# A change to a kernel

A Trainium2 kernel in raw Bass. Each change is traced through the code before it is run; then its result is given, and at the end why.

## The inputs

The reference program's inputs, by name, type and shape:

~~~text
x: float32 [12500, 48]
src: int32 [200000]
dst: int32 [200000]
edge_attr_32: float32 [200000, 32]
edge_attr_48: float32 [200000, 48]
L0_gnn_W1: float32 [128, 128]
L0_gnn_b1: float32 [128]
L0_gnn_W2: float32 [128, 48]
L0_gnn_b2: float32 [48]
L1_gnn_eps: float32 [1]
~~~

## The kernel

This version passes the check below. Parts that the changes do not touch are left out, as marked.

~~~python
from contextlib import ExitStack
import concourse.bass as bass
from concourse import mybir
F32 = mybir.dt.float32
I32 = mybir.dt.int32
U32 = mybir.dt.uint32
ALU = mybir.AluOpType
ACT = mybir.ActivationFunctionType
AX = mybir.AxisListType
N = 12500
D = 48
DE = 32
H = 128
E = 200000
P = 128
TILES = 4
# ... lines 17 to 39 stand in the diff
        def sb(name, shape, dt=F32):
            return ctx.enter_context(nc.sbuf_tensor(name, shape, dt))
        def pb(name, shape, dt=F32):
            return ctx.enter_context(nc.psum_tensor(name, shape, dt))
        def sem(name):
            return ctx.enter_context(nc.semaphore(name))
        def sems(name, n):
            return [sem(f"{name}{k}") for k in range(n)]
        x1_dram = nc.dram_tensor("x1_dram", (N, D), F32, kind="Internal").ap()
        table = [nc.dram_tensor(f"table{n}_dram", (TROWS, D), F32, kind="Internal").ap() for n in range(2)]
        ident_sb = sb("ident_sb", [P, P])
        iota_sb = sb("iota_sb", [P, WIN])
        center_sb = sb("center_sb", [D, D])
        w1_dst = sb("w1_dst", [D, H])
        w2_sb = sb("w2_sb", [H, D])
        b1_sb = sb("b1_sb", [H, 1])
        b2_sb = sb("b2_sb", [P, D])
# ... lines 57 to 72 stand in the diff
        x_win = sb("x_win", [D, UNROLL, WIN])
        w_edge = sb("w_edge", [P, UNROLL, H])
        edgeT = sb("edgeT", [P, 2, GE])
        hT = sb("hT", [H, 2, GE])
# ... lines 77 to 92 stand in the diff
        earlier_sb = sb("earlier_sb", [P, P])
        spare_sb = sb("spare_sb", [P, 1])
# ... lines 95 to 100 left out
        ps_t = [pb(f"ps_t{k}", [P, GE]) for k in range(2)]
        ps_h = [pb(f"ps_h{k}", [H, GE]) for k in range(2)]
# ... lines 103 to 113 stand in the diff
        s_wide = sem("s_wide")
        s_windows = sem("s_windows")
# ... lines 116 to 122 stand in the diff
        s_x = sem("s_x")
        s_x1 = sem("s_x1")
        s_out = sem("s_out")
        N_CONST = 14
# ... lines 127 to 133 stand in the diff
                      "msg", "row", "same", "merged", "addend", "added", "step")
            return {w: sem(f"g{n}_{w}") for w in counts}
        S0, S1 = layer_sems(0), layer_sems(1)
        G0, G1 = general_sems(0), general_sems(1)
        block = ctx.enter_context(nc.Block())
        def wait_group(eng, s, i, u, back=0):
            if isinstance(i, int) and UNROLL * i + u - back < 0:
                return
            eng.wait_ge(s, i * UNROLL + (u - back + 1))
        def wait_count(eng, s, h, per, n):
# ... lines 144 to 167 stand in the diff
                sp.dma_start(idx[:, slot:slot + 2, :].rearrange("p g t -> p (g t)"),
                             src_tiles[:, bass.ds(i * (UNROLL * TILES) + h * 2 * TILES, 2 * TILES)]).then_inc(done, 16)
            def load_e32(done, half, slot):
                sp.dma_start(edge[:, slot:slot + 2, :, 2 * D:P].rearrange("p g t f -> p (g t) f"),
                             e32[bass.ds(half, 1), :, :].rearrange("a p (t f) -> (a p) t f", f=DE)).then_inc(done, 16)
            def load_e48(done, half, slot):
                sp.dma_start(e48_sb[:, slot:slot + 2, :, :].rearrange("p g t f -> p (g t f)"),
                             e48[bass.ds(half, 1), :, :].rearrange("a p n -> (a p) n")).then_inc(done, 16)
            load_idx(S0["idx"][0], 0, 0, 0)
# ... lines 177 to 184 stand in the diff
                            load_idx(S0["idx"][u // 2], i, u // 2, u)
                        load_e32(S0["edges"][u // 2], i * 2 + u // 2, u)
# ... lines 187 to 205 stand in the diff
                def loads(h):
                    wait_count(sp, G["added"], h, 32 * TILES, 0)
                    sp.dma_start(idx[:, 0:2, :].rearrange("p g t -> p (g t)"),
                                 src_tiles[:, bass.ds(h * 2 * TILES, 2 * TILES)]).then_inc(G["idx"], 16)
                    (load_e48 if n else load_e32)(G["edges"], h, 0)
# ... lines 211 to 230 stand in the diff
        def _(pool):
            def gather(cols, rows_of, index, done):
# ... lines 233 to 239 stand in the diff
                    for t in range(TILES):
# ... lines 241 to 250 stand in the diff
                        pool.wait_ge(G["idx"], h * 16 + 16)
                        wait_count(pool, G["dst"], h, 2, u + 1)
                        pool.sem_inc(s_passed, 1)
                        for t in range(TILES):
                            gather(edge[:, u, t, D:2 * D], x1_dram if n else x, idx[:, u, t:t + 1], G["rows"])
                            if n == 0:
                                gather(edge[:, u, t, 0:D], x, dst_idx[:, t:t + 1], G["rows"])
                        for t in range(TILES):
                            wait_count(pool, G["addend"], h, 2 * TILES, u * TILES + t + 1)
                            pool.sem_inc(s_passed, 1)
                            pool.indirect_dma_start(out=table[n], in_=addend[:, :], in_offset=None, compute_op=ALU.add,
                                                    out_offset=bass.IndirectOffsetOnAxis(ap=target[:, :], axis=0),
                                                    ).then_inc(G["added"], 16)
                pool.wait_ge(G["table"], 16)
                peeled(pool, steps, HALVES)
            def general():
                for u in range(UNROLL):
                    pool.wait_ge(S0["rows"][u], 16 * TILES)
                general_layer(G0, 0)
                pool.wait_ge(s_x1, 16 * CHUNKS)
                general_layer(G1, 1)
            by_width(pool, general, windowed)
# ... lines 273 to 278 stand in the diff
                act.dma_start(dst[:, :], src).then_inc(s_const, 16)
            for u in range(UNROLL):
# ... lines 281 to 321 stand in the diff
                    nc.scalar.activation(edgeT[:, 0, :], ps_t[0][:, :], ACT.Copy).then_inc(G0["edgeT"], 1)
                    wait_count(act, G0["pre"], h, 2, u + 1)
                    nc.scalar.activation(hT[:, 0, :], ps_h[0][:, :], ACT.Relu, bias=b1_sb[:, :]).then_inc(G0["h"], 1)
            def general_steps1(h):
                for u in range(2):
                    wait_count(act, G1["sum"], h, 2, u + 1)
# ... lines 328 to 346 stand in the diff
                wait_group(pe, S["acc"], i, u, back=back + 1)
                wait_group(pe, S["msg"], i, u, back=back)
                v = (u - back) % UNROLL
                for t in range(TILES):
                    last = nc.tensor.matmul(ps_s[:, :], lhsT=msg[:, v % 2, t, :], rhs=edge[:, v, t, 0:WIN],
                                            start=(t == 0), stop=(t == TILES - 1))
                last.then_inc(S["seg"], 1)
            def output_layer(i, u, back):
                v = (u - back) % UNROLL
                wait_group(pe, S0["msg"], i, u, back=back + 1)
                wait_group(pe, S0["h"], i, u, back=back)
                for t in range(TILES):
# ... lines 359 to 366 stand in the diff
                    wait_group(pe, S0["onehot"], i, u)
                    wait_group(pe, S0["edgeT"], i, u, back=2)
                    pe.wait_ge(S0["rows"][u], i * (16 * TILES) + 16 * TILES)
                    for t in range(TILES):
                        last = nc.tensor.transpose(ps_t[u % 2][:, t * P:(t + 1) * P], edge[:, u, t, :], ident_sb[:, :])
                    last.then_inc(S0["trans"], 1)
                    nc.tensor.matmul(ps_a[:, :], lhsT=x_win[:, u, :], rhs=w1_dst[:, :], start=True, stop=True).then_inc(S0["awin"], 1)
                    if not first_group(i, u):
                        output_layer(i, u, 1)
                    wait_group(pe, S0["stat"], i, u)
                    wait_group(pe, S0["h"], i, u, back=2)
                    wait_group(pe, S0["edgeT"], i, u)
# ... lines 379 to 406 stand in the diff
                    wait_count(pe, G["dst"], h, 2, u + 1)
                    wait_count(pe, G["same"], h, 2 * TILES, n)
                    nc.tensor.transpose(ps_row, dst_f[:, t:t + 1].to_broadcast([P, P]), ident_sb[:, :]).then_inc(G["row"], 1)
# ... lines 410 to 413 left out
            def general_steps0(h):
                for u in range(2):
                    pe.wait_ge(G0["edges"], h * 16 + 16)
                    wait_count(pe, G0["rows"], h, 64 * TILES, (u + 1) * 32 * TILES)
                    for t in range(TILES):
                        last = nc.tensor.transpose(ps_t[0][:, t * P:(t + 1) * P], edge[:, u, t, :], ident_sb[:, :])
                    last.then_inc(G0["trans"], 1)
                    wait_count(pe, G0["edgeT"], h, 2, u + 1)
                    nc.tensor.matmul(ps_h[0][:, :], lhsT=w_full[:, :], rhs=edgeT[:, 0, :], start=True, stop=True).then_inc(G0["pre"], 1)
                    wait_count(pe, G0["h"], h, 2, u + 1)
                    for t in range(TILES):
                        last = nc.tensor.matmul(ps_m[:, t, :], lhsT=hT[:, 0, t * P:(t + 1) * P], rhs=w2_sb[:, :], start=True, stop=True)
                    last.then_inc(G0["msgp"], 1)
# ... lines 427 to 430 left out
            def general():
                pe.wait_ge(s_known, 2)
# ... lines 433 to 436 left out
        def _(dve):
            def linked(s):
                count = [0]
                def link(ins):
                    count[0] += 1
                    ins.then_inc(s, 1)
                    dve.wait_ge(s, count[0])
                return link
# ... lines 445 to 471 stand in the diff
                wait_group(dve, S["seg"], i, u, back=UNROLL - ahead)
                for t in range(TILES):
                    last = nc.vector.tensor_scalar(edge[:, (u + ahead) % UNROLL, t, 0:WIN], iota_sb[:, :],
                                                   rel[:, bass.ds(i * UNROLL + u + ahead, 1), t], None, ALU.is_equal)
                last.then_inc(S["onehot"], 1)
            def accumulate(S, n, i, u, back):
                first = dve.value_load(base_row[0:1, bass.ds(i * UNROLL + (u - back), 1)], min_val=0, max_val=N - WIN)
                wait_group(dve, S["acc"], i, u, back=back + 1)
                wait_group(dve, S["seg"], i, u, back=back)
                nc.vector.tensor_tensor(acc[n][0:D, bass.ds(first, WIN)], acc[n][0:D, bass.ds(first, WIN)], ps_s[:, :], ALU.add).then_inc(S["acc"], 1)
            def add_b2(done, slot):
                nc.vector.tensor_tensor(msg[:, slot, :, :], ps_m[:, :, :], b2_sb[:, :].unsqueeze(1).to_broadcast([P, TILES, D]),
                                        ALU.add).then_inc(done, 1)
            def offset_messages(i, u, back):
# ... lines 486 to 545 stand in the diff
                    count = [0]
                    def step(ins):
                        count[0] += 1
                        ins.then_inc(G["step"], 1)
                        wait_count(dve, G["step"], h, per_half[0], count[0])
                    for u in range(2):
                        dst_of = dst_t[:, bass.ds(h * (2 * TILES) + u * TILES, TILES)]
                        if n == 0:
                            step(nc.vector.tensor_scalar(dst_idx[:, :], dst_of, 0.0, None, ALU.add))
                        nc.vector.tensor_scalar(dst_f[:, :], dst_of, 0.0, None, ALU.add).then_inc(G["dst"], 1)
# ... lines 556 to 558 left out
                        else:
                            dve.wait_ge(G["edges"], h * 16 + 16)
                            wait_count(dve, G["rows"], h, 32 * TILES, (u + 1) * 16 * TILES)
                            nc.vector.tensor_tensor(pre1[:, 0, :, :], edge[:, u, :, D:2 * D], e48_sb[:, u, :, :], ALU.add).then_inc(G["sum"], 1)
                        for t in range(TILES):
                            m = u * TILES + t
                            wait_count(dve, G["dst"], h, 2, u + 1)
# ... lines 566 to 568 left out
                            step(nc.vector.tensor_tensor(same_earlier[:, :], same[:, :], earlier_sb[:, :], ALU.mult))
                            step(nc.vector.tensor_reduce(n_earlier[:, :], same_earlier[:, :], AX.X, ALU.add))
                            step(nc.vector.tensor_tensor(to_spare[:, :], spare_sb[:, :], dst_f[:, t:t + 1], ALU.subtract))
                            step(nc.vector.scalar_tensor_tensor(to_spare[:, :], n_earlier[:, :], 0.0, to_spare[:, :], ALU.is_gt, ALU.mult))
                            wait_count(dve, G["added"], h, 32 * TILES, 16 * m)
                            step(nc.vector.tensor_tensor(target[:, :], to_spare[:, :], dst_f[:, t:t + 1], ALU.add))
                            wait_count(dve, G["merged"], h, 2 * TILES, m + 1)
# ... lines 576 to 593 stand in the diff
                dve.wait_ge(s_xT, 16)
                general_layer(G0, S0, 0, link)
                dve.wait_ge(s_x1, 16 * CHUNKS)
                general_layer(G1, S1, 1, link)
            by_width(dve, general, windowed)
def kernel(**inputs):
# ... lines 600 to 602 left out
    x, src, dst = (np.asarray(inputs[k]) for k in ("x", "src", "dst"))
    e32, e48 = np.asarray(inputs["edge_attr_32"]), np.asarray(inputs["edge_attr_48"])
    def padded_rows(a, rows, fill):
        out = np.full((rows,) + a.shape[1:], fill, a.dtype)
        out[:a.shape[0]] = a
        return out
    def by_halves(a):
        f = a.shape[1]
# ... lines 611 to 624 stand in the diff
        "w2": np.asarray(inputs["L0_gnn_W2"]),
        "b1": np.asarray(inputs["L0_gnn_b1"]).reshape(H, 1),
        "b2": np.asarray(inputs["L0_gnn_b2"]).reshape(1, D),
        "eps": np.asarray(inputs["L1_gnn_eps"]).reshape(1, 1),
# ... lines 629 to 634 stand in the diff
    nc = bacc.Bacc("TRN2", target_bir_lowering=False, num_devices=1)
    args = [nc.dram_tensor(k, a.shape, mybir.dt.from_np(a.dtype), kind="ExternalInput").ap() for k, a in arrays.items()]
    out = nc.dram_tensor("out", (N, D), F32, kind="ExternalOutput").ap()
    build(nc, *args, out)
    return run_bass_kernel_spmd(nc, [arrays], core_ids=[0]).results[0]["out"]
~~~

## The check

Each version is built for the chip and then run in the instruction-level simulator with its race detector on. The run must end, and the outputs must be finite and agree with the reference within bounds. A version can fail by a data race, a semaphore race, a deadlock, NaN or inf, wrong values, a read of memory that it has not written, or a refusal by the build. The simulator fills memory that was never written with NaN and refuses most reads of bytes that still belong to an earlier tile. The race detector takes semaphore waits and drains, with what follows from them, as order. Queue order serves between TensorE's matmuls and transposes, except in the row-tile case below; on another engine it does not order a compute instruction's write after an earlier compute instruction's read, whatever the distance. It also counts as data races, when nothing orders them, two engines on one PSUM bank and 32-partition quadrant, reads included; two matmuls from different row tiles of one tiling mode into one bank and quadrant; and two Pool instructions in which different Q7 cores both read or both write the same 16 partitions, the cores being counted from each operand's start partition. A wait on an engine's compute instruction covers its earlier compute instructions. Most reads of SBUF or PSUM bytes last written under another tensor's name are refused, padding included.

## Change 1, to the kernel above

~~~diff
--- before.py
+++ after.py
@@ -17,23 +17,25 @@
 GE = P * TILES
 UNROLL = 4
 WIN = 48
-GROUPS = -(-E // (GE * UNROLL)) * UNROLL
-ITERS = GROUPS // UNROLL
-EPAD = GROUPS * GE
-HALVES = GROUPS // 2
-GP = GROUPS // 4
-BLK = 100
-NP = N // BLK
+GROUPS = -(-E // GE)
+ITERS = -(-GROUPS // UNROLL)
+LAST = GROUPS - 1 - (ITERS - 1) * UNROLL
+SLOTS = ITERS * UNROLL
+EPAD = SLOTS * GE
+HALVES = SLOTS // 2
 CHUNKS = 10
-CB = BLK // CHUNKS
-NBANKS = 4
+CN = N // CHUNKS
+CB = 10
+NP = CN // CB
+EARLY = CHUNKS - 1
+NORM_ITER = ITERS - 1 - EARLY
 ACCW = P * ITERS
 XROWS = N + 1
 TROWS = -(-(XROWS + P) // P) * P
 NORM_EPS = 1e-5
-assert NP * BLK == N and ACCW >= N and GP <= P and CB * D <= GE and WIN + D + DE == P
-assert 4 * GE + GROUPS * TILES + TROWS // P * D <= ACCW
-def build(nc, x, xT, src_tiles, dst_tiles, dst_groups, e32, e48, w1, w2, b1, b2, eps, ident, iota, center,
+assert CHUNKS * NP * CB == N and NP <= P and ACCW >= N and ITERS <= P and CB * D <= GE and WIN + D + DE == P
+assert UNROLL * GE + SLOTS * TILES + TROWS // P * D <= ACCW
+def build(nc, x, xT, src_tiles, dst_tiles, dst_groups, e32, e48, w1, w2, b1, b2, eps, ident, iota, center, normed,
           earlier, spare, out):
     ctx = ExitStack()
     with ctx:
@@ -57,16 +59,18 @@
         res_scale = sb("res_scale", [P, 1])
         norm_eps = sb("norm_eps", [P, 1])
         zeros = sb("zeros", [D, P])
-        ones = sb("ones", [GP, P])
-        low = sb("low", [GP, 4])
-        high = sb("high", [GP, 4])
-        base = sb("base", [GP, 4])
-        wide = sb("wide", [GP, 4])
-        spread = sb("spread", [GP, GP, 4])
-        base_row = sb("base_row", [1, GROUPS], I32)
+        ones = sb("ones", [ITERS, P])
+        low = sb("low", [ITERS, UNROLL])
+        high = sb("high", [ITERS, UNROLL])
+        base = sb("base", [ITERS, UNROLL])
+        wide = sb("wide", [ITERS, UNROLL])
+        normed_sb = sb("normed_sb", [ITERS, 1])
+        late = sb("late", [ITERS, UNROLL])
+        spread = sb("spread", [ITERS, ITERS, UNROLL])
+        base_row = sb("base_row", [1, SLOTS], I32)
         n_wide = sb("n_wide", [1, 1])
         n_wide_i = sb("n_wide_i", [1, 1], I32)
-        rel = sb("rel", [P, GROUPS + 1, TILES])
+        rel = sb("rel", [P, SLOTS, TILES])
         idx = sb("idx", [P, UNROLL, TILES], U32)
         edge = sb("edge", [P, UNROLL, TILES, P])
         e48_sb = sb("e48_sb", [P, UNROLL, TILES, D])
@@ -77,16 +81,17 @@
         pre1 = sb("pre1", [P, 2, TILES, D])
         msg = sb("msg", [P, 2, TILES, D])
         acc = [sb("acc0", [D, ACCW]), sb("acc1", [P, ACCW])]
-        dst_g = acc[1][0:GP, 0:4 * GE].bitcast(I32)
-        dst_t = acc[1][:, 4 * GE:4 * GE + GROUPS * TILES].bitcast(I32)
-        zero_table = acc[1][:, 4 * GE + GROUPS * TILES:4 * GE + GROUPS * TILES + TROWS // P * D]
-        feats = sb("feats", [NP, BLK, D])
-        resid = sb("resid", [NP, BLK, D])
-        square = sb("square", [NP, 2, CB, D])
-        mean = sb("mean", [NP, BLK])
-        var = sb("var", [NP, BLK])
-        std = sb("std", [NP, BLK])
-        rstd = sb("rstd", [NP, BLK])
+        dst_g = acc[1][0:ITERS, 0:UNROLL * GE].bitcast(I32)
+        dst_t = acc[1][:, UNROLL * GE:UNROLL * GE + SLOTS * TILES].bitcast(I32)
+        zero_table = acc[1][:, UNROLL * GE + SLOTS * TILES:UNROLL * GE + SLOTS * TILES + TROWS // P * D]
+        staged = sb("staged", [D, CN])
+        feats = sb("feats", [NP, CHUNKS, CB * D])
+        resid = sb("resid", [NP, CHUNKS, CB * D])
+        square = sb("square", [NP, 2, CB * D])
+        mean = sb("mean", [NP, CHUNKS, CB])
+        var = sb("var", [NP, CHUNKS, CB])
+        std = sb("std", [NP, CHUNKS, CB])
+        rstd = sb("rstd", [NP, CHUNKS, CB])
         dst_idx = sb("dst_idx", [P, TILES], U32)
         dst_f = sb("dst_f", [P, TILES])
         w_full = sb("w_full", [P, H])
@@ -103,11 +108,12 @@
         ps_a = pb("ps_a", [WIN, H])
         ps_m = pb("ps_m", [P, TILES, D])
         ps_s = pb("ps_s", [D, WIN])
-        ps_nodes = [*ps_t, *ps_h]
+        ps_nodes = pb("ps_nodes", [P, GE])[0:NP, 0:CB * D]
         ps_row, ps_merged = ps_t[1][:, 0:P], ps_h[1][:, 0:D]
         s_dst_g = sem("s_dst_g")
         s_dst_t = sem("s_dst_t")
         s_ident = sem("s_ident")
+        s_normed = sem("s_normed")
         s_const = sem("s_const")
         s_set = sem("s_set")
         s_spread = sem("s_spread")
@@ -116,7 +122,6 @@
         s_n_wide = sem("s_n_wide")
         s_known = sem("s_known")
         s_prologue = sem("s_prologue")
-        s_narrow = sem("s_narrow")
         s_general = sem("s_general")
         s_passed = sem("s_passed")
         s_xT = sem("s_xT")
@@ -127,7 +132,7 @@
         def layer_sems(n):
             per_slot = {"idx": 2, "edges": 2, "window": UNROLL, "rows": UNROLL}
             counts = ("onehot", "awin", "stat", "trans", "edgeT", "pre", "h", "msgp", "sum", "msg", "seg", "acc",
-                      "nodes", "resid", "square", "var", "std", "norm")
+                      "staged", "nodes", "resid", "square", "var", "std", "rstd", "norm")
             return {**{w: sems(f"s{n}_{w}", k) for w, k in per_slot.items()}, **{w: sem(f"s{n}_{w}") for w in counts}}
         def general_sems(n):
             counts = ("zeroed", "table", "idx", "edges", "dst", "rows", "trans", "edgeT", "pre", "h", "msgp", "sum",
@@ -144,24 +149,39 @@
             if isinstance(h, int) and per * h + n <= 0:
                 return
             eng.wait_ge(s, h * per + n)
-        def peeled(eng, body, count=ITERS):
+        def peeled(eng, body, count):
             body(0)
             with eng.Fori(1, count) as i:
                 body(i)
+        def layer(eng, body):
+            body(0, None)
+            with eng.Fori(1, NORM_ITER) as i:
+                body(i, None)
+            with eng.Fori(NORM_ITER, ITERS - 1) as i:
+                body(i, i - NORM_ITER)
+            body(ITERS - 1, None)
+        def groups_of(i):
+            return range(LAST + 1 if isinstance(i, int) and i == ITERS - 1 else UNROLL)
         def first_group(i, u):
             return isinstance(i, int) and i == 0 and u == 0
+        def last_group(i, u):
+            return isinstance(i, int) and i == ITERS - 1 and u == LAST
         def by_width(eng, general, windowed):
             eng.wait_ge(s_known, 2)
-            wide_groups = eng.value_load(n_wide_i[0:1, 0:1], min_val=0, max_val=GROUPS)
+            wide_groups = eng.value_load(n_wide_i[0:1, 0:1], min_val=0, max_val=SLOTS)
             with eng.If(wide_groups > 0):
                 general()
             with eng.Else():
                 windowed()
-        def store_nodes(sp, S, dram, done):
-            nodes = dram.rearrange("(p k) f -> p k f", p=NP)
-            for c in range(CHUNKS):
-                sp.wait_ge(S["norm"], c + 1)
-                sp.dma_start(nodes[:, c * CB:(c + 1) * CB, :], feats[:, c * CB:(c + 1) * CB, :]).then_inc(done, 16)
+        def one(t, c):
+            return t[:, bass.ds(c, 1)]
+        def by_chunk(sums):
+            return sums[0:D, 0:N].rearrange("d (c n) -> d c n", c=CHUNKS)
+        def by_node(dram):
+            return dram.rearrange("(c p k) f -> p c (k f)", c=CHUNKS, p=NP)
+        def store_chunk(sp, S, dram, done, c):
+            sp.wait_ge(S["norm"], c + 1)
+            sp.dma_start(one(by_node(dram), c), one(feats, c)).then_inc(done, 16)
         @block.sync
         def _(sp):
             def load_idx(done, i, h, slot):
@@ -177,8 +197,8 @@
             sp.dma_start(dst_g, dst_groups).then_inc(s_dst_g, 16)
             load_idx(S0["idx"][1], 0, 1, 2)
             sp.dma_start(dst_t, dst_tiles).then_inc(s_dst_t, 16)
-            def loads0(i):
-                for u in range(UNROLL):
+            def loads0(i, c):
+                for u in groups_of(i):
                     if u % 2 == 0:
                         wait_group(sp, S0["trans"], i, u + 1, back=UNROLL)
                         if not isinstance(i, int):
@@ -187,19 +207,29 @@
                     wait_group(sp, S0["awin"], i, u, back=UNROLL)
                     first = sp.value_load(base_row[0:1, bass.ds(i * UNROLL + u, 1)], min_val=0, max_val=N - WIN)
                     sp.dma_start(x_win[:, u, :], xT[:, bass.ds(first, WIN)]).then_inc(S0["window"][u], 16)
-            def loads1(i):
+                if c is not None:
+                    store_chunk(sp, S0, x1_dram, s_x1, c)
+            def loads1(i, c):
                 for h in range(2):
                     wait_group(sp, S1["sum"], i, 2 * h + 1, back=UNROLL)
                     load_idx(S1["idx"][h], i, h, 2 * h)
                     load_e48(S1["edges"][h], i * 2 + h, 2 * h)
+                if c is not None:
+                    store_chunk(sp, S1, out, s_out, c)
+            def loads_and_stores(loads):
+                with sp.Fori(1, NORM_ITER + 1) as i:
+                    loads(i, None)
+                with sp.Fori(NORM_ITER + 1, ITERS - 1) as i:
+                    loads(i, i - (NORM_ITER + 1))
+                loads(ITERS - 1, EARLY - 1)
             def windowed():
-                peeled(sp, loads0)
+                loads0(0, None)
+                loads_and_stores(loads0)
                 sp.wait_ge(S0["trans"], GROUPS)
-                loads1(0)
-                store_nodes(sp, S0, x1_dram, s_x1)
-                with sp.Fori(1, ITERS) as i:
-                    loads1(i)
-                store_nodes(sp, S1, out, s_out)
+                loads1(0, None)
+                store_chunk(sp, S0, x1_dram, s_x1, EARLY)
+                loads_and_stores(loads1)
+                store_chunk(sp, S1, out, s_out, EARLY)
                 sp.wait_ge(s_x1, 16 * CHUNKS)
                 sp.wait_ge(s_out, 16 * CHUNKS)
             def general_layer(G, n):
@@ -211,20 +241,20 @@
                 sp.wait_ge(G["zeroed"], 1)
                 sp.dma_start(table[n].rearrange("(p r) f -> p (r f)", p=P), zero_table).then_inc(G["table"], 16)
                 peeled(sp, loads, HALVES)
-                sp.wait_ge(G["added"], 16 * TILES * GROUPS)
+                sp.wait_ge(G["added"], 16 * TILES * SLOTS)
                 sp.wait_ge(G["table"], 16)
-                sp.dma_start(resid[:, :, :].rearrange("p k f -> p (k f)"),
-                             table[n][0:N, :].rearrange("(p k) f -> p (k f)", p=NP)).then_inc(G["table"], 16)
+                sp.dma_start(resid[:, :, :], by_node(table[n][0:N, :])).then_inc(G["table"], 16)
             def general():
                 for u in range(UNROLL):
                     sp.wait_ge(S0["rows"][u], 16 * TILES)
-                sp.dma_start(feats[:, :, :].rearrange("p k f -> p (k f)"),
-                             x[0:N, :].rearrange("(p k) f -> p (k f)", p=NP)).then_inc(s_x, 16)
+                sp.dma_start(feats[:, :, :], by_node(x[0:N, :])).then_inc(s_x, 16)
                 general_layer(G0, 0)
-                store_nodes(sp, S0, x1_dram, s_x1)
+                for c in range(CHUNKS):
+                    store_chunk(sp, S0, x1_dram, s_x1, c)
                 sp.wait_ge(s_x1, 16 * CHUNKS)
                 general_layer(G1, 1)
-                store_nodes(sp, S1, out, s_out)
+                for c in range(CHUNKS):
+                    store_chunk(sp, S1, out, s_out, c)
                 sp.wait_ge(s_out, 16 * CHUNKS)
             by_width(sp, general, windowed)
         @block.gpsimd
@@ -233,7 +263,7 @@
                 pool.indirect_dma_start(out=cols, out_offset=None, in_=rows_of,
                                         in_offset=bass.IndirectOffsetOnAxis(ap=index, axis=0)).then_inc(done, 16)
             def gathers(S, rows_of, read, i):
-                for u in range(UNROLL):
+                for u in groups_of(i):
                     pool.wait_ge(S["idx"][u // 2], i * 16 + 16)
                     wait_group(pool, S[read], i, u, back=UNROLL)
                     pool.sem_inc(s_passed, 1)
@@ -241,10 +271,14 @@
                         gather(edge[:, u, t, D:2 * D], rows_of, idx[:, u, t:t + 1], S["rows"][u])
             gathers(S0, x, "trans", 0)
             def windowed():
-                with pool.Fori(1, ITERS) as i:
-                    gathers(S0, x, "trans", i)
+                def others(S, rows_of, read):
+                    with pool.Fori(1, ITERS - 1) as i:
+                        gathers(S, rows_of, read, i)
+                    gathers(S, rows_of, read, ITERS - 1)
+                others(S0, x, "trans")
                 pool.wait_ge(s_x1, 16 * CHUNKS)
-                peeled(pool, lambda i: gathers(S1, x1_dram, "sum", i))
+                gathers(S1, x1_dram, "sum", 0)
+                others(S1, x1_dram, "sum")
             def general_layer(G, n):
                 def steps(h):
                     for u in range(2):
@@ -273,6 +307,7 @@
         @block.scalar
         def _(act):
             act.dma_start(ident_sb[:, :], ident).then_inc(s_ident, 16)
+            act.dma_start(normed_sb[:, :], normed).then_inc(s_normed, 16)
             for dst, src in ((iota_sb, iota), (w1_dst, w1[0:D, :]), (w2_sb, w2), (b1_sb, b1),
                              (b2_sb, b2.to_broadcast([P, D])), (res_scale, eps.to_broadcast([P, 1])),
                              (center_sb, center), (w_full, w1), (earlier_sb, earlier), (spare_sb, spare)):
@@ -281,41 +316,55 @@
                 act.dma_start(w_edge[D:P, u, :], w1[D:P, :]).then_inc(s_const, 16)
             act.dma_start(acc[0][:, 0:N], xT).then_inc(s_xT, 16)
             act.wait_ge(s_const, 16 * N_CONST)
-            def steps0(i):
-                for u in range(UNROLL):
+            def squares(S, slot, centred):
+                nc.scalar.activation(square[:, slot:slot + 1, :], centred, ACT.Square).then_inc(S["square"], 1)
+            def deviations(S, c):
+                act.wait_ge(S["var"], c + 1)
+                nc.scalar.activation(one(std, c), one(var, c), ACT.Sqrt, bias=norm_eps[0:NP, :], scale=1.0 / D).then_inc(S["std"], 1)
+            def squares_of_sums(n, S, c):
+                act.wait_ge(S["resid" if n else "nodes"], c + 1)
+                squares(S, 0, one(resid, c) if n else ps_nodes.unsqueeze(1))
+            def norm_steps_before(n, S, c, u):
+                if c is not None and u == 2:
+                    squares_of_sums(n, S, c)
+                if c is not None and u == 3:
+                    deviations(S, c)
+            def norm_steps_after(n, S, i, c, u):
+                if c is not None and u == 0:
+                    act.wait_ge(S["acc"], i * UNROLL)
+                    nc.scalar.activation(staged[:, :].unsqueeze(1), by_chunk(acc[n])[:, bass.ds(c, 1), :],
+                                         ACT.Copy).then_inc(S["staged"], 1)
+            def steps0(i, c):
+                for u in groups_of(i):
+                    norm_steps_before(0, S0, c, u)
                     wait_group(act, S0["pre"], i, u, back=2)
                     wait_group(act, S0["trans"], i, u)
                     nc.scalar.activation(edgeT[:, u % 2, :], ps_t[u % 2][:, :], ACT.Copy).then_inc(S0["edgeT"], 1)
                     wait_group(act, S0["msgp"], i, u, back=2)
                     wait_group(act, S0["pre"], i, u)
                     nc.scalar.activation(hT[:, u % 2, :], ps_h[u % 2][:, :], ACT.Relu, bias=b1_sb[:, :]).then_inc(S0["h"], 1)
-            def steps1(i):
-                for u in range(UNROLL):
+                    norm_steps_after(0, S0, i, c, u)
+            def steps1(i, c):
+                for u in groups_of(i):
+                    norm_steps_before(1, S1, c, u)
                     wait_group(act, S1["seg"], i, u, back=2)
                     wait_group(act, S1["sum"], i, u)
                     nc.scalar.activation(msg[:, u % 2, :, :], pre1[:, u % 2, :, :], ACT.Relu).then_inc(S1["msg"], 1)
-            def norm(S, in_psum):
+                    norm_steps_after(1, S1, i, c, u)
+            def windowed():
+                for n, S, steps in ((0, S0, steps0), (1, S1, steps1)):
+                    layer(act, steps)
+                    squares_of_sums(n, S, EARLY)
+                    deviations(S, EARLY)
+            def norm(S):
                 for c in range(CHUNKS + 1):
                     if c < CHUNKS:
                         if c >= 2:
                             act.wait_ge(S["var"], c - 1)
-                        if in_psum:
-                            act.wait_ge(S["nodes"], c + 1)
-                            centred = ps_nodes[c % NBANKS][0:NP, 0:CB * D].rearrange("p (k f) -> p k f", f=D)
-                        else:
-                            act.wait_ge(S["resid"], c + 1)
-                            centred = resid[:, c * CB:(c + 1) * CB, :]
-                        nc.scalar.activation(square[:, c % 2, :, :], centred, ACT.Square).then_inc(S["square"], 1)
+                        act.wait_ge(S["resid"], c + 1)
+                        squares(S, c % 2, one(resid, c))
                     if c >= 1:
-                        b = c - 1
-                        act.wait_ge(S["var"], b + 1)
-                        nc.scalar.activation(std[:, b * CB:(b + 1) * CB], var[:, b * CB:(b + 1) * CB], ACT.Sqrt,
-                                             bias=norm_eps[0:NP, :], scale=1.0 / D).then_inc(S["std"], 1)
-            def windowed():
-                peeled(act, steps0)
-                norm(S0, in_psum=True)
-                peeled(act, steps1)
-                norm(S1, in_psum=False)
+                        deviations(S, c - 1)
             def general_steps0(h):
                 for u in range(2):
                     wait_count(act, G0["trans"], h, 2, u + 1)
@@ -328,19 +377,19 @@
                     nc.scalar.activation(msg[:, 0, :, :], pre1[:, 0, :, :], ACT.Relu).then_inc(G1["msg"], 1)
             def general():
                 peeled(act, general_steps0, HALVES)
-                norm(S0, in_psum=False)
+                norm(S0)
                 peeled(act, general_steps1, HALVES)
-                norm(S1, in_psum=False)
+                norm(S1)
             act.wait_ge(s_set, 1)
             by_width(act, general, windowed)
         @block.tensor
         def _(pe):
             pe.wait_ge(s_set, 1)
             pe.wait_ge(s_spread, 1)
-            nc.tensor.matmul(ps_t[0][:, 0:GROUPS], lhsT=ones[:, :], rhs=spread[:, :, :].rearrange("p q c -> p (q c)"),
+            nc.tensor.matmul(ps_t[0][:, 0:SLOTS], lhsT=ones[:, :], rhs=spread[:, :, :].rearrange("p q c -> p (q c)"),
                              start=True, stop=True).then_inc(s_windows, 1)
             pe.wait_ge(s_wide, 1)
-            nc.tensor.matmul(ps_t[1][:, 0:4], lhsT=ones[:, :], rhs=wide[:, :], start=True, stop=True).then_inc(s_n_wide, 1)
+            nc.tensor.matmul(ps_t[1][:, 0:UNROLL], lhsT=ones[:, :], rhs=wide[:, :], start=True, stop=True).then_inc(s_n_wide, 1)
             pe.wait_ge(s_ident, 16)
             pe.wait_ge(s_const, 16 * N_CONST)
             def sum_messages(S, i, u, back):
@@ -359,8 +408,8 @@
                     last = nc.tensor.matmul(ps_m[:, t, :], lhsT=hT[:, v % 2, t * P:(t + 1) * P], rhs=w2_sb[:, :],
                                             start=True, stop=True)
                 last.then_inc(S0["msgp"], 1)
-            def steps0(i):
-                for u in range(UNROLL):
+            def steps0(i, c):
+                for u in groups_of(i):
                     pe.wait_ge(S0["window"][u], i * 16 + 16)
                     wait_group(pe, S0["stat"], i, u, back=1)
                     pe.wait_ge(S0["edges"][u // 2], i * 16 + 16)
@@ -379,28 +428,31 @@
                     nc.tensor.matmul(ps_h[u % 2][:, :], lhsT=w_edge[:, u, :], rhs=edgeT[:, u % 2, :], start=True, stop=True).then_inc(S0["pre"], 1)
                     if not first_group(i, u):
                         sum_messages(S0, i, u, 1)
-            def steps1(i):
-                for u in range(UNROLL):
+                    if c is not None and u == 1:
+                        pe.wait_ge(S0["staged"], c + 1)
+                        to_nodes(S0, staged[:, :])
+            def steps1(i, c):
+                for u in groups_of(i):
                     wait_group(pe, S1["onehot"], i, u)
                     sum_messages(S1, i, u, 0)
-            def to_nodes(S, n, freed):
+                    if c is not None and u == 1:
+                        pe.wait_ge(S1["staged"], c + 1)
+                        to_nodes(S1, staged[:, :])
+            def to_nodes(S, sums):
+                for k in range(CB):
+                    last = nc.tensor.matmul(ps_nodes[:, k * D:(k + 1) * D], lhsT=sums[:, k:k + (NP - 1) * CB + 1:CB],
+                                            rhs=center_sb[:, :], start=True, stop=True)
+                last.then_inc(S["nodes"], 1)
+            def last_to_nodes(S, n):
                 pe.wait_ge(S["acc"], GROUPS)
-                for c in range(CHUNKS):
-                    if c >= NBANKS:
-                        pe.wait_ge(S[freed], c - NBANKS + 1)
-                    for k in range(CB):
-                        first = c * CB + k
-                        last = nc.tensor.matmul(ps_nodes[c % NBANKS][0:NP, k * D:(k + 1) * D],
-                                                lhsT=acc[n][0:D, first:first + (NP - 1) * BLK + 1:BLK],
-                                                rhs=center_sb[:, :], start=True, stop=True)
-                    last.then_inc(S["nodes"], 1)
+                to_nodes(S, acc[n][0:D, EARLY * CN:N])
             def windowed():
-                peeled(pe, steps0)
-                output_layer(ITERS, 0, 1)
-                sum_messages(S0, ITERS, 0, 1)
-                to_nodes(S0, 0, "norm")
-                peeled(pe, steps1)
-                to_nodes(S1, 1, "resid")
+                layer(pe, steps0)
+                output_layer(ITERS - 1, LAST + 1, 1)
+                sum_messages(S0, ITERS - 1, LAST + 1, 1)
+                last_to_nodes(S0, 0)
+                layer(pe, steps1)
+                last_to_nodes(S1, 1)
             def merge_tiles(G, h, u):
                 for t in range(TILES):
                     n = u * TILES + t
@@ -445,27 +497,28 @@
             link = linked(s_prologue)
             nc.vector.memset(zeros[:, :], 0.0)
             nc.vector.memset(norm_eps[:, :], NORM_EPS)
-            nc.vector.memset(rel[:, GROUPS:GROUPS + 1, :], -1.0)
             link(nc.vector.memset(ones[:, :], 1.0))
             dve.sem_inc(s_set, 1)
             dve.wait_ge(s_dst_g, 16)
-            by_group = dst_g.rearrange("p (g e) -> p g e", g=4)
+            by_group = dst_g.rearrange("p (g e) -> p g e", g=UNROLL)
             link(nc.vector.tensor_reduce(low[:, :], by_group, AX.X, ALU.min))
             link(nc.vector.tensor_scalar(base[:, :], low[:, :], float(N - WIN), None, ALU.min))
             dve.wait_ge(s_ident, 16)
-            nc.vector.tensor_tensor(spread[:, :, :], ident_sb[0:GP, 0:GP].unsqueeze(2).to_broadcast([GP, GP, 4]),
-                                    base[:, :].unsqueeze(1).to_broadcast([GP, GP, 4]), ALU.mult).then_inc(s_spread, 1)
+            nc.vector.tensor_tensor(spread[:, :, :], ident_sb[0:ITERS, 0:ITERS].unsqueeze(2).to_broadcast([ITERS, ITERS, UNROLL]),
+                                    base[:, :].unsqueeze(1).to_broadcast([ITERS, ITERS, UNROLL]), ALU.mult).then_inc(s_spread, 1)
+            dve.wait_ge(s_normed, 16)
+            nc.vector.tensor_scalar(late[:, :], base[:, :], normed_sb[:, :], None, ALU.is_lt)
             link(nc.vector.tensor_reduce(high[:, :], by_group, AX.X, ALU.max))
             link(nc.vector.tensor_tensor(high[:, :], high[:, :], base[:, :], ALU.subtract))
-            nc.vector.tensor_scalar(wide[:, :], high[:, :], float(WIN), None, ALU.is_ge).then_inc(s_wide, 1)
+            nc.vector.scalar_tensor_tensor(wide[:, :], high[:, :], float(WIN), late[:, :], ALU.is_ge, ALU.max).then_inc(s_wide, 1)
             dve.wait_ge(s_windows, 1)
-            nc.vector.tensor_copy(base_row[:, :], ps_t[0][0:1, 0:GROUPS]).then_inc(s_known, 1)
+            nc.vector.tensor_copy(base_row[:, :], ps_t[0][0:1, 0:SLOTS]).then_inc(s_known, 1)
             dve.wait_ge(s_n_wide, 1)
-            link(nc.vector.tensor_reduce(n_wide[:, :], ps_t[1][0:1, 0:4], AX.X, ALU.add))
+            link(nc.vector.tensor_reduce(n_wide[:, :], ps_t[1][0:1, 0:UNROLL], AX.X, ALU.add))
             nc.vector.tensor_copy(n_wide_i[:, :], n_wide[:, :]).then_inc(s_known, 1)
             dve.wait_ge(s_dst_t, 16)
-            link(nc.vector.tensor_tensor(rel[:, 0:GROUPS, :], dst_t.rearrange("p (g t) -> p g t", t=TILES),
-                                         ps_t[0][:, 0:GROUPS].unsqueeze(2).to_broadcast([P, GROUPS, TILES]), ALU.subtract))
+            link(nc.vector.tensor_tensor(rel[:, :, :], dst_t.rearrange("p (g t) -> p g t", t=TILES),
+                                         ps_t[0][:, 0:SLOTS].unsqueeze(2).to_broadcast([P, SLOTS, TILES]), ALU.subtract))
             dve.wait_ge(s_const, 16 * N_CONST)
             link(nc.vector.tensor_scalar(res_scale[:, :], res_scale[:, :], 2.0, None, ALU.add))
             def onehot(S, i, u, ahead=0):
@@ -486,60 +539,72 @@
                 wait_group(dve, S0["seg"], i, u, back=back + 2)
                 wait_group(dve, S0["msgp"], i, u, back=back)
                 add_b2(S0["msg"], (u - back) % 2)
-            def steps0(i):
+            def steps0(i, c):
                 nc.vector.tensor_copy(acc[1][0:D, bass.ds(i * P, P)], zeros[:, :])
-                for u in range(UNROLL):
+                for u in groups_of(i):
                     wait_group(dve, S0["pre"], i, u, back=UNROLL)
                     wait_group(dve, S0["awin"], i, u)
                     nc.vector.tensor_copy(w_edge[0:WIN, u, :], ps_a[:, :]).then_inc(S0["stat"], 1)
-                    onehot(S0, i, u, ahead=1)
+                    if not last_group(i, u):
+                        onehot(S0, i, u, ahead=1)
                     if not first_group(i, u):
                         offset_messages(i, u, 1)
                         accumulate(S0, 0, i, u, 1)
-            def steps1(i):
-                for u in range(UNROLL):
-                    onehot(S1, i, u, ahead=1)
+                    norm_steps(S0, c, u, in_psum)
+            def steps1(i, c):
+                for u in groups_of(i):
+                    if not last_group(i, u):
+                        onehot(S1, i, u, ahead=1)
+                    if c is not None and u == 2:
+                        add_residual(S1, c)
                     wait_group(dve, S1["msg"], i, u, back=2)
                     dve.wait_ge(S1["edges"][u // 2], i * 16 + 16)
                     dve.wait_ge(S1["rows"][u], i * (16 * TILES) + 16 * TILES)
                     nc.vector.tensor_tensor(pre1[:, u % 2, :, :], edge[:, u, :, D:2 * D], e48_sb[:, u, :, :], ALU.add).then_inc(S1["sum"], 1)
                     if not first_group(i, u):
                         accumulate(S1, 1, i, u, 1)
-            def chunk(t, c):
-                return t[:, c * CB:(c + 1) * CB]
+                    norm_steps(S1, c, u, in_resid)
+            def as_nodes(t):
+                return t.rearrange("p c (k f) -> p (c k) f", f=D)
+            def flat(t):
+                return t.rearrange("p c k -> p (c k)")
             def over_features(t):
-                return t.unsqueeze(2).to_broadcast([NP, CB, D])
-            def norm(S, link, center, in_psum):
-                for c in range(CHUNKS + 1):
-                    if c < CHUNKS:
-                        center(c)
-                        dve.wait_ge(S["square"], c + 1)
-                        nc.vector.tensor_reduce(chunk(var, c), square[:, c % 2, :, :], AX.X, ALU.add).then_inc(S["var"], 1)
-                    if c >= 1:
-                        b = c - 1
-                        centred = (ps_nodes[b % NBANKS][0:NP, 0:CB * D].rearrange("p (k f) -> p k f", f=D) if in_psum
-                                   else resid[:, b * CB:(b + 1) * CB, :])
-                        dve.wait_ge(S["std"], b + 1)
-                        link(nc.vector.reciprocal(chunk(rstd, b), chunk(std, b)))
-                        nc.vector.tensor_tensor(feats[:, b * CB:(b + 1) * CB, :], centred, over_features(chunk(rstd, b)), ALU.mult).then_inc(S["norm"], 1)
+                return flat(t).unsqueeze(2).to_broadcast([NP, CB, D])
+            def add_residual(S, c):
+                dve.wait_ge(S["nodes"], c + 1)
+                nc.vector.scalar_tensor_tensor(one(resid, c), one(feats, c), res_scale[0:NP, :], ps_nodes.unsqueeze(1),
+                                               ALU.mult, ALU.add).then_inc(S["resid"], 1)
+            def sum_squares(S, c, slot):
+                dve.wait_ge(S["square"], c + 1)
+                nc.vector.tensor_reduce(flat(one(var, c)), as_nodes(square[:, slot:slot + 1, :]), AX.X, ALU.add).then_inc(S["var"], 1)
+            def divide(S, c, centred):
+                dve.wait_ge(S["std"], c + 1)
+                nc.vector.reciprocal(one(rstd, c), one(std, c)).then_inc(S["rstd"], 1)
+                dve.wait_ge(S["rstd"], c + 1)
+                nc.vector.tensor_tensor(as_nodes(one(feats, c)), centred, over_features(one(rstd, c)), ALU.mult).then_inc(S["norm"], 1)
+            def in_psum(c):
+                return ps_nodes.rearrange("p (k f) -> p k f", f=D)
+            def in_resid(c):
+                return as_nodes(one(resid, c))
+            def norm_steps(S, c, u, centred):
+                if c is not None and u == 2:
+                    sum_squares(S, c, 0)
+                if c is not None and u == 3:
+                    divide(S, c, centred(c))
             def windowed():
-                link = linked(s_narrow)
-                def center1(c):
-                    dve.wait_ge(S1["nodes"], c + 1)
-                    summed = ps_nodes[c % NBANKS][0:NP, 0:CB * D].rearrange("p (k f) -> p k f", f=D)
-                    nc.vector.scalar_tensor_tensor(resid[:, c * CB:(c + 1) * CB, :], feats[:, c * CB:(c + 1) * CB, :],
-                                                   res_scale[0:NP, :], summed, ALU.mult, ALU.add).then_inc(S1["resid"], 1)
                 onehot(S0, 0, 0)
                 dve.wait_ge(s_xT, 16)
-                peeled(dve, steps0)
-                offset_messages(ITERS, 0, 1)
-                accumulate(S0, 0, ITERS, 0, 1)
+                layer(dve, steps0)
+                offset_messages(ITERS - 1, LAST + 1, 1)
+                accumulate(S0, 0, ITERS - 1, LAST + 1, 1)
                 onehot(S1, 0, 0)
-                norm(S0, link, lambda c: None, in_psum=True)
-                peeled(dve, steps1)
-                accumulate(S1, 1, ITERS, 0, 1)
-                dve.wait_ge(s_x1, 16 * CHUNKS)
-                norm(S1, link, center1, in_psum=False)
+                sum_squares(S0, EARLY, 0)
+                divide(S0, EARLY, in_psum(EARLY))
+                layer(dve, steps1)
+                accumulate(S1, 1, ITERS - 1, LAST + 1, 1)
+                add_residual(S1, EARLY)
+                sum_squares(S1, EARLY, 0)
+                divide(S1, EARLY, in_resid(EARLY))
             def general_layer(G, S, n, link):
                 per_half = [0]
                 def steps(h):
@@ -576,18 +641,23 @@
                             nc.vector.tensor_copy(addend[:, :], ps_merged).then_inc(G["addend"], 1)
                     per_half[0] = count[0]
                 def center(c):
-                    r, f = resid[:, c * CB:(c + 1) * CB, :], feats[:, c * CB:(c + 1) * CB, :]
+                    r, f, m = one(resid, c), one(feats, c), one(mean, c)
                     if n == 0:
                         link(nc.vector.tensor_tensor(r, r, f, ALU.add))
                     else:
                         link(nc.vector.scalar_tensor_tensor(r, f, res_scale[0:NP, :], r, ALU.mult, ALU.add))
-                    link(nc.vector.tensor_reduce(chunk(mean, c), r, AX.X, ALU.add))
-                    link(nc.vector.tensor_scalar(chunk(mean, c), chunk(mean, c), 1.0 / D, None, ALU.mult))
-                    nc.vector.tensor_tensor(r, r, over_features(chunk(mean, c)), ALU.subtract).then_inc(S["resid"], 1)
+                    link(nc.vector.tensor_reduce(flat(m), as_nodes(r), AX.X, ALU.add))
+                    link(nc.vector.tensor_scalar(m, m, 1.0 / D, None, ALU.mult))
+                    nc.vector.tensor_tensor(as_nodes(r), as_nodes(r), over_features(m), ALU.subtract).then_inc(S["resid"], 1)
                 nc.vector.memset(zero_table, 0.0).then_inc(G["zeroed"], 1)
                 peeled(dve, steps, HALVES)
                 dve.wait_ge(G["table"], 32)
-                norm(S, link, center, in_psum=False)
+                for c in range(CHUNKS + 1):
+                    if c < CHUNKS:
+                        center(c)
+                        sum_squares(S, c, c % 2)
+                    if c >= 1:
+                        divide(S, c - 1, in_resid(c - 1))
             def general():
                 link = linked(s_general)
                 dve.wait_ge(s_x, 16)
@@ -611,14 +681,14 @@
         a = padded_rows(a, EPAD, 0).reshape(HALVES, 2, P, TILES * f)
         return np.ascontiguousarray(a.transpose(0, 2, 1, 3)).reshape(HALVES, P, 2 * TILES * f)
     def by_tiles(a, fill):
-        a = padded_rows(a, EPAD, fill).reshape(GROUPS, P, TILES)
-        return np.ascontiguousarray(a.transpose(1, 0, 2)).reshape(P, GROUPS * TILES)
+        a = padded_rows(a, EPAD, fill).reshape(SLOTS, P, TILES)
+        return np.ascontiguousarray(a.transpose(1, 0, 2)).reshape(P, SLOTS * TILES)
     arrays = {
         "x": padded_rows(x, XROWS, 0),
         "xT": np.ascontiguousarray(x.T),
         "src_tiles": by_tiles(src, 0).view(np.uint32),
         "dst_tiles": by_tiles(dst, N),
-        "dst_groups": padded_rows(dst, EPAD, dst[-1]).reshape(GP, 4 * GE),
+        "dst_groups": padded_rows(dst, EPAD, dst[-1]).reshape(ITERS, UNROLL * GE),
         "e32": by_halves(e32),
         "e48": by_halves(e48),
         "w1": np.asarray(inputs["L0_gnn_W1"]),
@@ -629,6 +699,7 @@
         "ident": np.eye(P, dtype=np.float32),
         "iota": np.tile(np.arange(WIN, dtype=np.float32), (P, 1)),
         "center": (np.eye(D) - 1.0 / D).astype(np.float32),
+        "normed": (np.clip(np.arange(ITERS) - NORM_ITER + 1, 0, EARLY) * np.float32(CN)).astype(np.float32).reshape(ITERS, 1),
         "earlier": np.tril(np.ones((P, P), np.float32), -1),
         "spare": (N + 1 + np.arange(P, dtype=np.float32)).reshape(P, 1),
     }
~~~

### Trace

1. The diff in order.
- Constants: GROUPS=391 (was 392), ITERS=98, LAST=390-388=2, SLOTS=392, EPAD=200704, HALVES=196, CN=1250, CB=10, NP=125, EARLY=9, NORM_ITER=88.
- Buffers: `normed_sb`, `late`, `staged` are new; `rel` loses its extra group; `feats`, `resid`, `square`, `mean`, `var`, `std`, `rstd` are laid out by chunk.
- PSUM: `ps_nodes` becomes its own bank instead of the four `ps_t`/`ps_h` banks.
- Semaphores: `s_normed`, `staged`, `rstd` added; `s_narrow` removed.
- `layer`, `groups_of`, `last_group`, `store_chunk` are new; `loads0`, `loads1`, `loads_and_stores` on SP.
- Pool: `gathers` peels trips 0 and 97.
- ACT: squares, deviations and the `staged` copy are woven into the trips.
- PE: `to_nodes` woven in, `last_to_nodes` after the layer.
- DVE: prologue adds `late`; norm steps woven in; the explicit `s_x1` wait is dropped on the windowed path.
- Host: arrays reshaped, `normed` added.

2. Space and operands. The printed tensors sum to roughly 190,000 bytes per partition: the two `acc` take 100,352, `feats` and `resid` 38,400, `staged` 5,000. The Trainium skill's SBUF page gives about 208 KiB usable, so this is not close. `ps_nodes` is 512 fp32, one bank; with two `ps_t`, two `ps_h`, `ps_a`, `ps_m` and `ps_s` that makes eight tensors, and eight banks exist. The overlay assert is 2048+1568+99*48=8368 <= 12544. The lhsT slice `sums[:, k:k + 1241:10]` ends at 1250 for k=9, inside `staged`.

3. Prologue. Does `late` have a writer for its scalar? `normed_sb` is DMAed, and `dve.wait_ge(s_normed, 16)` precedes the read. `late` is read by `wide` after two linked instructions whose waits cover it. For i=88 `normed` is 1250 and for i=96 it is 11250. With sorted destinations the base at group 352 is near 11264 and at group 384 near 12288, so `late` is 0. With about 32 nodes per 512 edges against WIN=48, the windowed path is the expected one.

4. Early chunks. Is chunk c final when ACT copies it? At i=88+c ACT waits `S["acc"] >= 4i`. Groups from 4i onwards have base at least 1250*(c+1), or `late` would have chosen the general path. The concurrent DVE adds are therefore at columns above the copied chunk. This closes.

5. Reuse of `staged` and `ps_nodes`. ACT's copy in trip i+1 needs acc 4(i+1). DVE's add for group 4i+3 waited for its `seg`, which PE issued after `to_nodes` of trip i. That same DVE add follows `divide` at u=3 of trip i, so the bank's reader is finished as well. The final `last_to_nodes` waits for acc 391, which is reached: trip 97 adds groups 387, 388, 389 and the tail call adds 390.

6. One-hots. `rel` now ends at index 391. At i=97, u=2 `last_group` suppresses the ahead write; the largest index used is 390. The onehot count is 1+390=391, matching PE's last wait. This closes.

7. The removed `s_x1` wait on DVE. Could layer 1's `divide` overwrite `feats` while x1 is being stored? Pool's layer 1 gathers wait for `s_x1` 160, and DVE waits for `rows` in each layer 1 trip before any norm step, so the order follows by chain.

8. SP and Pool trip counts in layer 0, the last trip. SP now runs `loads0(0, None)`, Fori 1..88, Fori 89..96, then `loads(ITERS - 1, EARLY - 1)`, which is `loads0(97, 8)` with a Python int. Inside `loads0` stands `if not isinstance(i, int):`, and the next line, indented beneath it, is `load_idx(S0["idx"][u // 2], i, u // 2, u)`. Line 184 is the condition and line 185 the load, so nothing is hidden between them. The guard existed because trip 0's index loads are issued ahead of the function: `load_idx(S0["idx"][0], 0, 0, 0)` and `load_idx(S0["idx"][1], 0, 1, 2)`. In the earlier version only trip 0 had an int index. Does trip 97 now skip its load? Yes: `isinstance(97, int)` is true. `load_e32`, one indentation level out, still runs.

9. The count. `S0["idx"][0]` receives 16 from the prologue and 16 from each of trips 1..96: 97*16 = 1552. Pool's `others(S0, x, "trans")` ends with `gathers(S, rows_of, read, ITERS - 1)`. Its first wait is `pool.wait_ge(S["idx"][0], 97 * 16 + 16)`, that is 1568. No other printed line increments `S0["idx"][0]`; layer 1 uses `S1["idx"]`. The wait can never be met. For a middle trip, say i=50, the load at i=50 brings the value to 816, equal to the wait's 816, so earlier trips run normally.

10. What follows. Pool stops before gathering group 388. PE waits `S0["rows"][0] >= 97*64+64`, which never comes, so `trans` stops at 388. ACT waits for the transpose of group 388. DVE cannot reach acc 391, chunk 9 is never normalised, and `s_x1` never reaches 160. SP waits for `trans` 391. Every engine stalls.

11. Does anything rescue this? `wait_ge` takes no account of the int type, and `wait_group` would only skip a negative index. In layer 1 `load_idx` is unconditional, so the flaw is confined to layer 0. The general path would avoid it, but step 3 points to the windowed one.

12. Weighing. The new accesses to `acc`, `staged`, `ps_nodes` and `feats` close. The missing sixteen on each of `S0["idx"][0]` and `S0["idx"][1]` in trip 97 is certain on every schedule of the windowed path. The forecast is a hang, with Pool waiting for 1568 while the semaphore rests at 1552.

Verdict before the run: it deadlocks (chance of passing: 3 in 100).

### Result

The version deadlocked.

~~~text
DeadlockException: Deadlock detected!
simulate(): machine quiescent with 23 timeline(s) still parked — deadlock:
  core 0 I-1182: parked on SemWait { wait: SyncWait { sync_type: semaphore, id: 118, ant_name: Some("s0_idx0"), wait_mode: sem_ge_imm, wait_value: Some(1568), wait_reg: None }, receive_overhead_ns: 8 }
  core 0 I-1719: parked on SemWait { wait: SyncWait { sync_type: semaphore, id: 133, ant_name: Some("s0_trans"), wait_mode: sem_ge_imm, wait_value: Some(389), wait_reg: None }, receive_overhead_ns: 8 }
  core 0 I-2600: parked on SemWait { wait: SyncWait { sync_type: semaphore, id: 126, ant_name: Some("s0_rows0"), wait_mode: sem_ge_imm, wait_value: Some(6272), wait_reg: None }, receive_overhead_ns: 29 }
  core 0 I-4650: parked on SemWait { wait: SyncWait { sync_type: semaphore, id: 131, ant_name: Some("s0_awin"), wait_mode: sem_ge_imm, wait_value: Some(389), wait_reg: None }, receive_overhead_ns: 7 }
[cut]
~~~

## Trying a fix

Steps 8 and 9 found this fault. The 1568 on `s0_idx0` is Pool's wait, the 6272 on `s0_rows0` PE's, the 389 on `s0_trans` ACT's, and the 389 on `s0_awin` DVE's; the rest is cut. The guard must exempt trip 0 alone.

~~~diff
--- before.py
+++ after.py
@@ -202,5 +202,5 @@
                     if u % 2 == 0:
                         wait_group(sp, S0["trans"], i, u + 1, back=UNROLL)
-                        if not isinstance(i, int):
+                        if not first_group(i, 0):
                             load_idx(S0["idx"][u // 2], i, u // 2, u)
                         load_e32(S0["edges"][u // 2], i * 2 + u // 2, u)
~~~

Trip 97 now issues both index loads, so each `S0["idx"]` semaphore reaches 98 * 16 = 1568. The loads follow waits for `trans` 386 and 388, which cover the gathers that read the old indices. Layer 1 reloads the slots after `trans` 391. The unused fourth slot is harmless. The main risk is a race in the woven norm steps that the hang hid, but their waits close when traced. Chance of passing: 87 in 100.

The patched version passed the check.

The run confirms that the patch cures the fault. The patch adds no wait and gives up no part of the change. It says nothing of the general path, which that input does not take, and the patched version was not run on a chip. The forecast's "that the hang hid" goes too far: in layer 0, chunks 0 to 8 are normalised in trips 88 to 96, before the stall. Of the norm steps, only those of chunk 9 and of layer 1 were hidden.

## Why change 1 failed

The rule that decides the case comes from the code: a wait for a count needs every increment that makes up the count. Before the change, `peeled` gave SP an int index in trip 0 only, and the index loads of that trip stood ahead of `loads0`, so the int test meant "first trip". The Trainium skill's page on debugging hangs names unsatisfiable semaphore waits as a usual cause of a hang, so a chip would stall too (not run).

The trace in hindsight. Steps 8 and 9 decided it, and the deadlock and the pass bear them out.

Step 5 is false where it says "acc 391, which is reached". In layer 0 of this version DVE parks on `awin` before it adds group 387, so `acc` stays at 387. Step 10 says itself that 391 is not reached.

The patched version keeps the accesses of steps 4 to 7 unchanged. Its pass supports, in the simulator, that they close.

To carry over. When a change peels a further trip of a loop with a Python integer index, check every `isinstance(i, int)` guard that stood for the first trip, and recount the increments against the peeled trip's waits.
